# A change to a kernel

A Trainium2 kernel in Tile for eight cores. Each change is traced through the code before it is run; then its result is given, and at the end why.

## The inputs

From the reference program:

~~~python
kernel_name = 'mk_flamingo_gated_d1_seqx_r2_0164e8'
~~~

The reference program's inputs, by name, type and shape, before any split over the cores:

~~~text
x: bfloat16 [4, 2048, 512]
ctx_768: bfloat16 [4, 77, 384]
g_xattn: bfloat16 [1]
g_ffn: bfloat16 [1]
L0_xattn_Wq: bfloat16 [512, 1024]
L0_xattn_Wk: bfloat16 [384, 1024]
L0_xattn_Wv: bfloat16 [384, 1024]
L0_xattn_Wo: bfloat16 [1024, 512]
L0_xattn_bo: bfloat16 [512]
L0_ffn_W: bfloat16 [8, 512, 512]
L0_ffn_b: bfloat16 [8, 512]
L0_ffn_logits: bfloat16 [8]
L0_ffn_u: bfloat16 [8]
~~~

## The kernel

This version passes the check below.

~~~python
import math
from concourse import bass, mybir
from concourse.libnrt import ArmIdentity
from concourse.masks import make_identity
from concourse.kernels.custom_comms.operand import get_peer_info
ACT = mybir.ActivationFunctionType
ALU = mybir.AluOpType
AX = mybir.AxisListType
ENG = mybir.EngineType
BF = mybir.dt.bfloat16
F32 = mybir.dt.float32
U32 = mybir.dt.uint32
H, DH, J = 16, 64, 77
D, CD, ID = 512, 384, 1024
NT = 8
PW = 2 * J
UW = 8 * J
VS = 128 + PW
EPS = 1e-5
SCALE = 0.125
N_ARMS = 128
XG = (2, 2, 4)
HB = 2 * PW
SHARED = (3, 4, 5, 6, 7)
def input_shard_spec():
    return {
        "x": (("core_a", "core_b"), "hbm", None),
        "ctx_768": (("core_a", "core_b"), None, None),
        "L0_xattn_Wq": (None, "hbm"),
        "L0_xattn_Wk": (None, "hbm"),
        "L0_xattn_Wv": (None, "hbm"),
        "L0_xattn_Wo": ("hbm", None),
    }
def _root_table():
    arms = [ArmIdentity(k, n=N_ARMS) for k in range(N_ARMS)]
    return {(a.node_id_4, a.logical): a.pa for a in arms}
def kernel(tc, ins, outs):
    nc = tc.nc
    ins = {k: (v[:] if len(v.shape) == 1 else v[tuple([slice(None)] * len(v.shape))]) for k, v in ins.items()}
    x, ctx = ins["x"], ins["ctx_768"]
    out = outs[0][:, :, :].flatten_outer_dims()
    xin = x.flatten_outer_dims().rearrange("(t p) d -> p t d", p=128)
    roots = _root_table()
    with (
        tc.sbuf_pool(name="const", bufs=1) as cp,
        tc.sbuf_pool(name="stat", bufs=6) as sp,
        tc.sbuf_pool(name="work", bufs=3) as wp,
        tc.psum_pool(name="psS", bufs=2) as psS,
        tc.psum_pool(name="psT", bufs=2) as psT,
        tc.psum_pool(name="psM", bufs=2) as psM,
        tc.collective(replica_groups=[list(range(8))],
                      shared_outs=[(recv := cp.tile([128, 7, NT, D], BF, name="recv"))[:],
                                   (aoth := cp.tile([128, 4, UW + 2], BF, name="aoth"))[:],
                                   (both := cp.tile([128, 5, D], BF, name="both"))[:]], sems=NT + 11) as cc,
        tc.manual_schedule(engines={ENG.PE, ENG.Activation, ENG.DVE, ENG.Pool}),
    ):
        ys = cp.tile([128, NT, D], BF, name="ys")
        x_t = [cp.tile([128, n, D], BF, name=f"xg{i}") for i, n in enumerate(XG)]
        x_sb = [x_t[i][:, j, :] for i, n in enumerate(XG) for j in range(n)]
        ctx_sb = cp.tile([J, CD], BF, name="ctx")
        wk = cp.tile([128, 3, 512], BF, name="wk")
        wq = [cp.tile([128, 4, 256], BF, name=f"wq{i}") for i in range(2)]
        wv = cp.tile([128, 3, 512], BF, name="wv")
        wo = cp.tile([128, 4, D], BF, name="wo")
        wf = cp.tile([128, 4, D], BF, name="wf")
        wfc = cp.tile([128, 4, D], BF, name="wfc")
        bf_bc = cp.tile([128, D], BF, name="bf_bc")
        bo_sb = cp.tile([1, D], BF, name="bo_sb")
        g_sb = cp.tile([128, 2], BF, name="g_sb")
        lu = cp.tile([1, 2, 8], BF, name="lu")
        def xload(i):
            t0 = sum(XG[:i])
            (nc.scalar if i == 2 else nc.sync).dma_start(x_t[i][:], xin[:, t0:t0 + XG[i], :])
        nc.scalar.dma_start(ctx_sb[:], ctx[0])
        nc.scalar.preload_act_table_set("natural_log_exp_and_others")
        nc.scalar.dma_start(lu[:, 0, :], ins["L0_ffn_logits"].unsqueeze(0))
        nc.scalar.dma_start(lu[:, 1, :], ins["L0_ffn_u"].unsqueeze(0))
        for c0, c1 in ((0, 2), (2, 3)):
            nc.sync.dma_start(wk[:, c0:c1, :], ins["L0_xattn_Wk"].rearrange("(c p) n -> p c n", p=128)[:, c0:c1, :])
        for i in range(2):
            nc.sync.dma_start(wq[i][:], ins["L0_xattn_Wq"].rearrange("(c p) n -> p c n", p=128)
                              [:, :, i * 256:(i + 1) * 256])
        nc.sync.dma_start(g_sb[:, 0:1], ins["g_xattn"].partition_broadcast(128))
        nc.sync.dma_start(g_sb[:, 1:2], ins["g_ffn"].partition_broadcast(128))
        xload(0)
        nc.sync.dma_start(wv[:], ins["L0_xattn_Wv"].rearrange("(c p) n -> p c n", p=128))
        nc.sync.dma_start(bo_sb[:], ins["L0_xattn_bo"].unsqueeze(0))
        nc.sync.dma_start(wo[:], ins["L0_xattn_Wo"].rearrange("(c p) n -> p c n", p=128))
        xload(1)
        ident = cp.tile([128, 128], BF, name="ident")
        make_identity(nc, ident[:])
        kbd = cp.tile([128, 4, PW], BF, name="kbd")
        vz = cp.tile([128, 4 * VS], BF, name="vz")
        bown = cp.tile([128, 5, D], BF, name="bown")
        aown = cp.tile([128, 4, UW + 2], BF, name="aown")
        nc.gpsimd.memset(aown[:, :, UW:UW + 2], 1.0)
        ab, bb = [aown, aoth], [bown, both]
        wqT = cp.tile([128, 4, D], BF, name="wqT")
        xTs = [cp.tile([128, 4, 128], BF, name=f"xT{t}") for t in range(NT)]
        ctxT = cp.tile([128, 3, J], BF, name="ctxT")
        warm = cp.tile([128, 512], BF, name="warm")
        nc.vector.memset(warm[:].bitcast(U32), 0)
        epsb = cp.tile([128, 1], F32, name="epsb")
        nc.vector.memset(epsb[:], EPS)
        lnsc = cp.tile([128, 1], F32, name="lnsc")
        nc.vector.memset(lnsc[:], math.log(SCALE))
        nmean = cp.tile([128, 128], BF, name="nmean")
        nc.vector.memset(nmean[:], -1.0 / D)
        nc.vector.memset(kbd[:].bitcast(U32), 0)
        nc.vector.memset(vz[:].bitcast(U32), 0)
        NP = 4
        pbuf = []
        for i in range(NP):
            pb = cp.tile([128, 5 * 128], BF, name=f"pb{i}")
            nc.vector.memset(pb[:, UW:], 0.0)
            if i % 2 == 0:
                nc.vector.memset(pb[:, UW:UW + 1], 1.0)
            pbuf.append(pb)
        bsel = cp.tile([1, 128], BF, name="bsel")
        nc.vector.memset(bsel[:], 0.0)
        th = cp.tile([128, 2], F32, name="th")
        def gates(step):
            if step == 0:
                nc.scalar.activation(th[:], g_sb[:], ACT.Exp, scale=2.0)
                nc.gpsimd.tensor_scalar(th[:], th[:], 1.0, None, ALU.add)
            else:
                nc.vector.reciprocal(th[:], th[:])
                nc.gpsimd.tensor_scalar(th[:], th[:], -2.0, 1.0, ALU.mult, ALU.add)
                r = UW - 4 * 128
                nc.gpsimd.tensor_copy(bsel[:, r:r + 1], th[0:1, 0:1])
        sel = cp.tile([1, 64], F32, name="sel")
        lmax, lsum, gum, z, mx = sel[:, 0:1], sel[:, 1:2], sel[:, 8:16], sel[:, 16:24], sel[:, 24:32]
        ex = sel[:, 32:40]
        idx = cp.tile([1, 8], U32, name="idx")
        def expert(step):
            if step == 0:
                nc.vector.tensor_reduce(lmax, lu[:, 0, :], AX.X, ALU.max)
                nc.gpsimd.tensor_tensor(z, lu[:, 0, :], lmax.to_broadcast([1, 8]), ALU.subtract)
            elif step == 1:
                nc.scalar.activation(gum, lu[:, 1, :], ACT.Ln)
                nc.scalar.activation(ex, z, ACT.Exp)
                nc.scalar.activation(gum, gum, ACT.Ln, scale=-1.0)
            elif step == 2:
                nc.vector.tensor_reduce(lsum, ex, AX.X, ALU.add)
            elif step == 3:
                nc.scalar.activation(lsum, lsum, ACT.Ln)
                nc.gpsimd.tensor_tensor(z, z, lsum.to_broadcast([1, 8]), ALU.subtract)
                nc.gpsimd.tensor_tensor(z, z, gum, ALU.subtract)
            else:
                nc.vector.max(mx, z)
                nc.vector.max_index(idx[:], mx, z)
                e = nc.sync.value_load(idx[0:1, 0:1], min_val=0, max_val=7)
                nc.sync.dma_start(
                    wf[:], ins["L0_ffn_W"][bass.ds(e, 1), :, :].rearrange("o (c p) n -> p (o c) n", p=128))
                nc.sync.dma_start(
                    bf_bc[:], ins["L0_ffn_b"][bass.ds(e, 1), :].rearrange("o d -> (o d)").partition_broadcast(128))
        def warm_up(n):
            ps = psM.tile([128, 512], F32, tag="M", name="warm_ps")
            for _ in range(n):
                nc.tensor.matmul(ps[:], warm[:, 0:128], warm[:], start=True, stop=True)
        def stats(src, ag):
            st = sp.tile([128, 6], F32, tag="bst", name="bst")
            nc.vector.bn_stats(st[:], src)
            nc.vector.bn_aggr(ag, st[:])
        sx = cp.tile([128, NT], F32, name="sx")
        sxx = cp.tile([128, NT], F32, name="sxx")
        rs1 = cp.tile([128, NT], F32, name="rs1")
        junk = cp.tile([128, D], BF, name="junk")
        def ln1_sq(t):
            nc.scalar.activation(junk[:], x_sb[t], ACT.Square, accum_out=sxx[:, t:t + 1])
        def ln1_mean(t):
            s1 = sx[:, t:t + 1]
            nc.scalar.activation(s1, s_ps[t, 0][:, 1, HB:HB + 1], ACT.Square, scale=1.0 / D)
            nc.gpsimd.tensor_scalar(s1, s1, -1.0, EPS, ALU.mult, ALU.add)
        def ln1_rstd(t):
            rs = rs1[:, t:t + 1]
            nc.scalar.activation(rs, sxx[:, t:t + 1], ACT.Ln, bias=sx[:, t:t + 1], scale=1.0 / D)
            nc.scalar.activation(rs, rs, ACT.Exp, bias=lnsc[:], scale=-0.5)
        xT_ps = {}
        def xT(t):
            xT_ps[t] = psT.tile([128, 5, 128], BF, tag="T", name="xT_ps")
            for k in range(4):
                nc.tensor.transpose(xT_ps[t][:, k, :], x_sb[t][:, k * 128:(k + 1) * 128], ident[:])
        def xT_copy(t, eng=nc.scalar.copy):
            eng(xTs[t][:], xT_ps[t][:, 0:4, :])
        wm = cp.tile([128, 4], F32, name="wm")
        wm_ps = psS.tile([128, 2, 512], F32, tag="S", name="wm_ps")
        def wq_mean(j):
            for i in (2 * j, 2 * j + 1):
                for k in range(4):
                    nc.tensor.matmul(wm_ps[:, j, i:i + 1], wq[j][:, k, (i % 2) * 128:(i % 2 + 1) * 128],
                                     nmean[:, 0:1], start=k == 0, stop=k == 3)
            nc.vector.tensor_copy(wm[:, 2 * j:2 * j + 2], wm_ps[:, j, 2 * j:2 * j + 2])
        def wq_t(i):
            dst = wqT[:, i, :].rearrange("p (k r) -> p k r", k=4)
            for k0, k1 in ((0, 2), (2, 4)) if i == 3 else ((0, 4),):
                act = i % 2 and k0 == 0
                pool, tag = (psT, "T") if act else (psM, "M")
                ps = pool.tile([128, 5, 128], BF, tag=tag, name="wT_ps")
                for k in range(k0, k1):
                    nc.tensor.transpose(ps[:, k, :], wq[i // 2][:, k, (i % 2) * 128:(i % 2 + 1) * 128], ident[:])
                if act:
                    lo = nc.scalar.activation(dst[:, k0:k1], ps[:, k0:k1], ACT.Identity, bias=wm[:, i:i + 1])
                else:
                    hi = nc.vector.tensor_scalar(dst[:, k0:k1], ps[:, k0:k1], wm[:, i:i + 1], None, ALU.add)
            if i == 3:
                tc.declare_no_dep(hi.ins, lo.ins, reason="they use different columns")
        def afold(c):
            if c == 2:
                ps = [psM.tile([128, 512], F32, tag="M", name="a_ps") for _ in range(2)]
            else:
                a2 = psS.tile([128, 2, 512], F32, tag="S", name="a_ps")
                ps = [a2[:, 0, :], a2[:, 1, :]]
            for i in range(4):
                nc.tensor.matmul(ps[i // 2][:, (i % 2) * PW:(i % 2 + 1) * PW],
                                 wqT[:, i, c * 128:(c + 1) * 128], kbd[:, i, :], start=True, stop=True)
            lo = nc.scalar.copy(aown[:, c, 0:HB], ps[0][:, 0:HB])
            hi = nc.vector.tensor_copy(aown[:, c, HB:UW], ps[1][:, 0:HB])
            tc.declare_no_dep(hi.ins, lo.ins, reason="they use different banks and columns")
        def ctx_t():
            ct = psT.tile([128, 5, 128], BF, tag="T", name="cT_ps")
            for k in range(3):
                nc.tensor.transpose(ct[:, k, :J], ctx_sb[:, k * 128:(k + 1) * 128], ident[:J, :J])
            nc.vector.tensor_copy(ctxT[:], ct[:, 0:3, :J])
        def proj(w):
            ps = psT.tile([128, 320], F32, tag="T", name="kv_ps")
            for i in range(4):
                for k in range(3):
                    nc.tensor.matmul(ps[:, i * J:(i + 1) * J], w[:, k, i * 128:(i + 1) * 128],
                                     ctxT[:, k, :], start=k == 0, stop=k == 2)
            return ps[:, 0:4 * J].rearrange("p (i j) -> p i j", i=4)
        def kproj():
            src = proj(wk)
            lo = nc.scalar.copy(kbd[0:64, :, 0:J], src[0:64])
            hi = nc.vector.tensor_copy(kbd[64:128, :, J:PW], src[64:128])
            tc.declare_no_dep(hi.ins, lo.ins, reason="they use different partitions")
        def vz_copy(src):
            dst = vz[:].rearrange("p (i w) -> p i w", w=VS)
            lo = nc.scalar.mul(dst[0:64, :, 0:J], src[0:64], th[0:64, 0:1])
            hi = nc.vector.tensor_scalar(dst[64:128, :, J:PW], src[64:128], th[64:128, 0:1], None, ALU.mult)
            tc.declare_no_dep(hi.ins, lo.ins, reason="they use different partitions")
        def bfold(c):
            pool, tag = (psT, "T") if c % 2 else (psM, "M")
            ps = pool.tile([128, 512], F32, tag=tag, name="b_ps")
            prs = [i for i in (c - 1, c) if 0 <= i < 4]
            for n, i in enumerate(prs):
                w0 = i * 256 + (c - i) * 128
                nc.tensor.matmul(ps[:], vz[:, w0:w0 + 128], wo[:, i, :],
                                 start=n == 0, stop=n == len(prs) - 1 and c < 4)
            if c == 4:
                nc.tensor.matmul(ps[:], bsel[:], bo_sb[:], start=False, stop=True)
            if c in (0, 1, 3):
                nc.vector.tensor_copy(bown[:, c, :], ps[:])
            else:
                nc.scalar.copy(bown[:, c, :], ps[:])
        def swap(dst, src, sem):
            for arm in tc.SwitchCoreId([ENG.Pool], n=N_ARMS):
                pi = get_peer_info(arm.pa, roots[(arm.node_id_4, arm.logical ^ 1)])
                cc.remote_dma(dst[:], src[:], remote_sem=sem, pid=pi.peer_pid,
                              routing_id=pi.peer_routing_id, dma_engine_mask=pi.peer_dma_mask)
                back = get_peer_info(roots[(arm.node_id_4, arm.logical ^ 1)], arm.pa)
                cc.wait_inc(sem, bin(back.peer_dma_mask).count("1"), acquire=[dst[:]])
        s_ps, pes, sms, pbs, pts, o_ps, x2s, x2Ts, x2ps = {}, {}, {}, {}, {}, {}, {}, {}, {}
        def s_mm(t, u, ks=range(4)):
            if 0 in ks:
                s_ps[t, u] = psS.tile([128, 2, 512], F32, tag="S", name="s_ps")
            ps = s_ps[t, u]
            for k in ks:
                for b in range(2):
                    n = HB + 1 if (u, b) == (0, 1) else HB
                    nc.tensor.matmul(ps[:, b, 0:n], xTs[t][:, k, :], ab[u][:, k, b * HB:b * HB + n],
                                     start=k == 0, stop=False, skip_group_check=True)
        nms, p_ps = {}, {}
        def s_max(t, u):
            nm = nms[t, u] = sp.tile([128, 8], BF, tag="nm", name="nm")
            sv = s_ps[t, u][:, :, 0:2 * PW]
            nc.vector.tensor_reduce(nm[:], sv.rearrange("p b (h j) -> p b h j", j=J), AX.X, ALU.max,
                                    negate=True)
        def s_sub(t, u):
            for b in range(2):
                nc.tensor.matmul(s_ps[t, u][:, b, 0:2 * PW], ident[:],
                                 nms[t, u][:, 4 * b:4 * b + 4].unsqueeze(2).to_broadcast([128, 4, J]),
                                 start=False, stop=True, skip_group_check=True)
        diffs = {}
        def s_sub_dve(t, u):
            df = diffs[t, u] = wp.tile([128, UW], F32, tag="df", name="df")
            nc.vector.tensor_tensor(df[:].rearrange("p (b h j) -> p b h j", b=2, j=J),
                                    s_ps[t, u][:, :, 0:2 * PW].rearrange("p b (h j) -> p b h j", j=J),
                                    nms[t, u][:].rearrange("p (b h) -> p b h", b=2).unsqueeze(3)
                                    .to_broadcast([128, 2, 4, J]), ALU.add)
        def s_exp(t, u):
            pe = pes[t, u] = wp.tile([128, UW], BF, tag="pe", name="pe")
            if (t, u) in diffs:
                nc.scalar.activation(pe[:], diffs[t, u][:], ACT.Exp, scale=rs1[:, t:t + 1])
                return
            nc.scalar.activation(pe[:].rearrange("p (b n) -> p b n", b=2), s_ps[t, u][:, :, 0:2 * PW],
                                 ACT.Exp, scale=rs1[:, t:t + 1])
        def s_sum(t, u):
            sm = sms[t, u] = sp.tile([128, 8], F32, tag="sm", name="sm")
            nc.vector.tensor_reduce(sm[:], pes[t, u][:].rearrange("p (h j) -> p h j", j=J), AX.X, ALU.add)
        def s_rec(t, u):
            nc.vector.reciprocal(sms[t, u][:], sms[t, u][:])
        def s_norm(t, u):
            pb = pbs[t, u] = pbuf[2 * (t % 2) + u]
            eng = nc.vector if (t, u) in ((0, 1), (NT - 1, 1)) else nc.gpsimd
            n = 5 if (t, u) in ((0, 0), (NT - 1, 1)) or u == 0 and t in SHARED else 8
            lo = eng.tensor_tensor(pb[:, 0:n * J].rearrange("p (h j) -> p h j", j=J),
                                   pes[t, u][:, 0:n * J].rearrange("p (h j) -> p h j", j=J),
                                   sms[t, u][:, 0:n].unsqueeze(2).to_broadcast([128, n, J]), ALU.mult)
            if (t, u) in ((0, 0), (NT - 1, 1)):
                hi = (nc.vector if t == 0 else nc.gpsimd).tensor_tensor(pb[:, n * J:UW].rearrange("p (h j) -> p h j", j=J),
                                             pes[t, u][:, n * J:].rearrange("p (h j) -> p h j", j=J),
                                             sms[t, u][:, n:].unsqueeze(2).to_broadcast([128, 8 - n, J]), ALU.mult)
                tc.declare_no_dep(hi.ins, lo.ins, reason="they use different columns")
                return
            for h in range(n, 8):
                hi = nc.scalar.mul(pb[:, h * J:(h + 1) * J], pes[t, u][:, h * J:(h + 1) * J], sms[t, u][:, h:h + 1])
                tc.declare_no_dep(hi.ins, lo.ins, reason="they use different columns")
        def p_t(t, u):
            pt = psT.tile([128, 5, 128], BF, tag="T", name="pT_ps")
            for c in range(5):
                nc.tensor.transpose(pt[:, c, :], pbs[t, u][:, c * 128:(c + 1) * 128], ident[:])
            p_ps[t, u] = pt
        def p_copy(t, u, eng=nc.scalar.copy):
            pts[t, u] = wp.tile([128, 5, 128], BF, tag="pts", name="pts")
            eng(pts[t, u][:], p_ps[t, u][:])
        def out_last(u, b, cs):
            for c in cs:
                nc.tensor.matmul(o_ps[NT - 1][b][:, 0, 0:256], pts[NT - 1, u][:, c, :],
                                 bb[u][:, c, b * 256:b * 256 + 256], start=False, stop=u == 1 and c == 4,
                                 skip_group_check=True)
        def out_mm(t, u, cs=range(5)):
            if u == 0:
                o_ps[t] = psM.tile([128, 512], F32, tag="M", name="o_ps")
            for c in cs:
                nc.tensor.matmul(o_ps[t][:], pts[t, u][:, c, :], bb[u][:, c, :], start=u == 0 and c == 0,
                                 stop=u == 1 and c == 4)
        r2s, x1bs, f_ps = {}, {}, {}
        def resid(t):
            x2s[t] = wp.tile([128, D], BF, tag="x2", name="x1")
            nc.vector.tensor_tensor(x2s[t][:], o_ps[t][:], x_sb[t], ALU.add)
        ag2 = {}
        def ln2_stats(t):
            ag2[t] = sp.tile([128, 2], F32, tag="bag", name="bag")
            stats(x2s[t][:], ag2[t][:])
        def ln2_rstd(t):
            r = r2s[t] = sp.tile([128, 1], F32, tag="rs", name="rs")
            nc.scalar.activation(r[:], ag2[t][:, 1:2], ACT.Ln, bias=epsb[:])
            nc.scalar.activation(r[:], r[:], ACT.Exp, scale=-0.5)
        def add_bias(t):
            x1bs[t] = wp.tile([128, D], F32, tag="x1b", name="x1b")
            nc.gpsimd.tensor_tensor(x1bs[t][:], x2s[t][:], bf_bc[:], ALU.add)
        def x2_t(t):
            x2ps[t] = psT.tile([128, 5, 128], BF, tag="T", name="x2T_ps")
            for k in range(4):
                nc.tensor.transpose(x2ps[t][:, k, :], x2s[t][:, k * 128:(k + 1) * 128], ident[:])
        def x2_copy(t):
            x2Ts[t] = wp.tile([128, 4, 128], BF, tag="x2T", name="x2T")
            if t == 0:
                nc.vector.tensor_scalar(x2Ts[t][:], x2ps[t][:, 0:4, :], th[:, 1:2], None, ALU.mult)
            elif t < NT - 2:
                nc.scalar.mul(x2Ts[t][:], x2ps[t][:, 0:4, :], th[:, 1:2])
            else:
                nc.scalar.copy(x2Ts[t][:], x2ps[t][:, 0:4, :])
        def ffn_mm(t, ks=range(4)):
            if ks[0] == 0:
                f_ps[t] = psM.tile([128, 512], F32, tag="M", name="f_ps")
            for k in ks:
                nc.tensor.matmul(f_ps[t][:], x2Ts[t][:, k, :], (wfc if t < NT - 2 else wfs)[:, k, :], start=k == 0, stop=k == 3)
        def ffn_add(t):
            nc.vector.scalar_tensor_tensor(ys[:, t, :], f_ps[t][:], r2s[t][:, 0:1], x1bs[t][:], ALU.mult, ALU.add)
        rows = out[1024:, :].rearrange("(s t p) d -> p s t d", s=7, t=NT)
        def send(t):
            pairs = ((1, 2), (4, 6), (2, 4), (6, 8))
            parts = {NT - 3: pairs, NT - 2: pairs, NT - 1: pairs}
            first = {NT - 3: NT - 1, NT - 2: NT + 3, NT - 1: NT + 7}.get(t, t)
            groups = [(lo, hi, cc.sems[first + k]) for k, (lo, hi) in enumerate(parts.get(t, ((1, 8),)))]
            halves = (slice(0, 256), slice(256, 512)) if t == NT - 1 else (slice(0, 512),)
            for arm in tc.SwitchCoreId([ENG.Pool, ENG.SP], n=N_ARMS):
                r = arm.logical % 8
                root = roots[(arm.node_id_4, arm.logical - r)]
                if r:
                    pi = get_peer_info(arm.pa, root)
                    (sem,) = [g[2] for g in groups if g[0] <= r < g[1]]
                    for cols in halves:
                        cc.remote_dma(recv[:, r - 1, t, cols], ys[:, t, cols], remote_sem=sem,
                                      pid=pi.peer_pid, routing_id=pi.peer_routing_id,
                                      dma_engine_mask=pi.peer_dma_mask)
                else:
                    if t == 0:
                        cc.wait_entry_barrier(synchronizes=[recv[:]])
                    nc.sync.dma_start(out[t * 128:(t + 1) * 128, :], ys[:, t, :])
                    for lo, hi, sem in groups:
                        inc = 0
                        for s in range(lo, hi):
                            src = roots[(arm.node_id_4, arm.logical + s)]
                            inc += bin(get_peer_info(src, arm.pa).peer_dma_mask).count("1") * len(halves)
                        cc.wait_inc(sem, inc, acquire=[recv[:, lo - 1:hi - 1, t, :]])
                    for lo, hi, sem in groups:
                        nc.sync.dma_start(rows[:, lo - 1:hi - 1, t, :], recv[:, lo - 1:hi - 1, t, :])
        warm_up(6)
        ctx_t()
        warm_up(1)
        kproj()
        wq_mean(0)
        wq_t(0)
        wq_t(1)
        wq_mean(1)
        wq_t(2)
        wq_t(3)
        xT(0)
        xT_copy(0, nc.vector.tensor_copy)
        gates(0)
        for c in range(3):
            afold(c)
        gates(1)
        kv = proj(wv)
        afold(3)
        vz_copy(kv)
        swap(aoth, aown, cc.sems[NT - 3])
        s_mm(0, 0)
        ln1_mean(0)
        ln1_sq(0)
        ln1_rstd(0)
        xT(1)
        s_max(0, 0)
        xT_copy(1)
        expert(0)
        bfold(0)
        bfold(1)
        bfold(2)
        s_sub(0, 0)
        s_exp(0, 0)
        expert(1)
        s_sum(0, 0)
        s_rec(0, 0)
        s_norm(0, 0)
        expert(2)
        expert(3)
        bfold(3)
        bfold(4)
        swap(both, bown, cc.sems[NT - 2])
        s_mm(0, 1)
        xT(2)
        s_max(0, 1)
        s_sub_dve(0, 1)
        expert(4)
        xT_copy(2, nc.vector.tensor_copy)
        p_t(0, 0)
        p_copy(0, 0)
        s_mm(1, 0)
        s_exp(0, 1)
        s_max(1, 0)
        ln1_sq(1)
        ln1_mean(1)
        xload(2)
        wmean = cp.tile([128, D], BF, name="wmean")
        def wf_mean():
            ps = psM.tile([128, 512], F32, tag="M", name="wf_ps")
            for k in range(4):
                nc.tensor.matmul(ps[:], nmean[:], wf[:, k, :], start=k == 0, stop=k == 3)
            return ps
        def wf_mean_copy(ps):
            nc.vector.tensor_copy(wmean[:], ps[:])
        wfs = cp.tile([128, 4, D], BF, name="wfs")
        def wf_scale(k):
            nc.gpsimd.tensor_scalar(wfs[:, k, :], wfc[:, k, :], th[:, 1:2], None, ALU.mult)
        def wf_center(eng, ks):
            for k in ks:
                eng.tensor_tensor(wfc[:, k, :], wf[:, k, :], wmean[:], ALU.add)
        def do(f, t, *a):
            if 0 <= t < NT:
                f(t, *a)
        def last_resid(t, b):
            cols = slice(b * 256, b * 256 + 256)
            ps = psS.tile([128, 2, 512], F32, tag="S", name="o7_ps")
            o_ps.setdefault(t, []).append(ps)
            nc.tensor.matmul(ps[:, 0, 0:256], ident[:], x_sb[t][:, cols], start=True, stop=False,
                             skip_group_check=True)
        sq2 = cp.tile([128, 2], F32, name="sq2")
        def ln2_sums(t):
            nc.scalar.activation(junk[:], x2s[t][:], ACT.Copy, accum_out=sq2[:, 0:1])
            nc.scalar.activation(sq2[:, 0:1], sq2[:, 0:1], ACT.Square, scale=1.0 / D)
            nc.gpsimd.tensor_scalar(sq2[:, 0:1], sq2[:, 0:1], -1.0, EPS, ALU.mult, ALU.add)
            nc.scalar.activation(junk[:], x2s[t][:], ACT.Square, accum_out=sq2[:, 1:2])
            r = r2s[t] = sp.tile([128, 1], F32, tag="rs", name="rs")
            nc.scalar.activation(r[:], sq2[:, 1:2], ACT.Ln, bias=sq2[:, 0:1], scale=1.0 / D)
            nc.scalar.activation(r[:], r[:], ACT.Exp, scale=-0.5)
        def tail(t):
            x1 = x2s[t] = wp.tile([128, D], BF, tag="x2", name="x1")
            x1b = x1bs[t] = wp.tile([128, D], F32, tag="x1b", name="x1b")
            xt = x2Ts[t] = wp.tile([128, 4, 128], BF, tag="x2T", name="x2T")
            st = cp.tile([128, 2, 6], F32, name="bst7")
            ag2[t] = sp.tile([128, 2], F32, tag="bag", name="bag")
            half = [slice(0, 256), slice(256, 512)]
            out_last(1, 0, range(5))
            nc.scalar.copy(x1[:, half[0]], o_ps[t][0][:, 0, 0:256])
            out_last(1, 1, range(5))
            nc.vector.bn_stats(st[:, 0, :], x1[:, half[0]])
            nc.gpsimd.tensor_tensor(x1b[:, half[0]], x1[:, half[0]], bf_bc[:, half[0]], ALU.add)
            nc.scalar.copy(x1[:, half[1]], o_ps[t][1][:, 0, 0:256])
            fs = [psM.tile([128, 512], F32, tag="M", name="f_ps") for _ in range(2)]
            for b in range(2):
                ps = psT.tile([128, 5, 128], BF, tag="T", name="x2T_ps")
                for k in (2 * b, 2 * b + 1):
                    nc.tensor.transpose(ps[:, k, :], x1[:, k * 128:(k + 1) * 128], ident[:])
                if b:
                    nc.scalar.copy(xt[:, 2:4, :], ps[:, 2:4, :])
                else:
                    nc.vector.tensor_copy(xt[:, 0:2, :], ps[:, 0:2, :])
            nc.vector.bn_stats(st[:, 1, :], x1[:, half[1]])
            nc.vector.bn_aggr(ag2[t][:], st[:])
            nc.gpsimd.tensor_tensor(x1b[:, half[1]], x1[:, half[1]], bf_bc[:, half[1]], ALU.add)
            ln2_rstd(t)
            for ks in ((0, 1), (2, 3)):
                for b in range(2):
                    for k in ks:
                        nc.tensor.matmul(fs[b][:, 0:256], xt[:, k, :], wfs[:, k, half[b]],
                                         start=k == 0, stop=k == 3, skip_group_check=True)
            for b in range(2):
                nc.vector.scalar_tensor_tensor(ys[:, t, half[b]], fs[b][:, 0:256], r2s[t][:, 0:1],
                                               x1b[:, half[b]], ALU.mult, ALU.add)
            send(t)
        s_sum(0, 1)
        s_rec(0, 1)
        s_norm(0, 1)
        out_mm(0, 0)
        ln1_rstd(1)
        s_sub(1, 0)
        s_exp(1, 0)
        xT(3)
        s_mm(1, 1)
        s_sum(1, 0)
        s_rec(1, 0)
        s_norm(1, 0)
        p_t(0, 1)
        p_copy(0, 1)
        s_mm(2, 0)
        s_max(1, 1)
        s_sub_dve(1, 1)
        s_exp(1, 1)
        wps = wf_mean()
        p_t(1, 0)
        wf_mean_copy(wps)
        p_copy(1, 0, nc.vector.tensor_copy)
        ln1_mean(2)
        wf_center(nc.gpsimd, (2, 3))
        s_max(2, 0)
        s_sum(1, 1)
        out_mm(0, 1)
        resid(0)
        s_rec(1, 1)
        s_norm(1, 1)
        xT_copy(3)
        ln1_sq(2)
        ln1_rstd(2)
        nc.scalar.mul(bf_bc[:], bf_bc[:], th[:, 1:2])
        s_sub_dve(2, 0)
        out_mm(1, 0)
        s_mm(2, 1, range(2))
        x2_t(0)
        x2_copy(0)
        s_exp(2, 0)
        s_mm(2, 1, range(2, 4))
        xT(4)
        wf_center(nc.vector, (0, 1))
        s_sum(2, 0)
        s_rec(2, 0)
        s_norm(2, 0)
        add_bias(0)
        ln2_stats(0)
        p_t(1, 1)
        p_copy(1, 1)
        ffn_mm(0)
        xT_copy(4)
        ln1_sq(3)
        ln2_rstd(0)
        s_max(2, 1)
        s_sub_dve(2, 1)
        out_mm(1, 1)
        p_t(2, 0)
        p_copy(2, 0)
        resid(1)
        ffn_add(0)
        send(0)
        s_exp(2, 1)
        for t in range(2, NT - 1):
            s_mm(t + 1, 0, range(1 if t == 3 else 0, 4))
            ln1_mean(t + 1)
            if t > 6:
                resid(t - 1)
            s_sum(t, 1)
            s_rec(t, 1)
            s_norm(t, 1)
            add_bias(t - 1)
            s_max(t + 1, 0)
            s_sub_dve(t + 1, 0)
            if t == 3:
                ffn_add(1)
                send(1)
            ln2_stats(t - 1)
            out_mm(t, 0)
            ln1_rstd(t + 1)
            x2_t(t - 1)
            x2_copy(t - 1)
            s_exp(t + 1, 0)
            do(xT, t + 3)
            s_mm(t + 1, 1)
            s_sum(t + 1, 0)
            s_rec(t + 1, 0)
            p_t(t, 1)
            p_copy(t, 1)
            do(xT_copy, t + 3)
            last = t == NT - 2
            if last:
                ln2_rstd(t - 1)
            s_norm(t + 1, 0)
            if not last:
                ln2_rstd(t - 1)
            if t < 6:
                wf_scale(t - 2)
            ffn_mm(t - 1)
            s_max(t + 1, 1)
            if last:
                out_mm(t, 1)
                s_sub(t + 1, 1)
            else:
                s_sub_dve(t + 1, 1)
            if t > 5:
                ffn_add(t - 1)
                send(t - 1)
            if not last:
                out_mm(t, 1)
            if t == 2:
                s_mm(4, 0, range(1))
            if t < 6:
                resid(t)
            if not 3 <= t <= 5:
                s_exp(t + 1, 1)
            p_t(t + 1, 0)
            if last:
                resid(t)
            p_copy(t + 1, 0, nc.vector.tensor_copy if t == 2 or last else nc.scalar.copy)
            if 3 <= t <= 5:
                ffn_add(t - 1)
                send(t - 1)
                s_exp(t + 1, 1)
            do(ln1_sq, t + 2)
        t = NT - 1
        add_bias(t - 1)
        last_resid(t, 0)
        x2_t(t - 1)
        x2_copy(t - 1)
        last_resid(t, 1)
        for c in range(3):
            for b in range(2):
                out_last(0, b, (c,))
        s_sum(t, 1)
        s_rec(t, 1)
        s_norm(t, 1)
        ln2_sums(t - 1)
        ffn_mm(t - 1, range(3))
        p_t(t, 1)
        p_copy(t, 1, nc.vector.tensor_copy)
        ffn_mm(t - 1, range(3, 4))
        for c in range(3, 5):
            for b in range(2):
                out_last(0, b, (c,))
        ffn_add(t - 1)
        send(t - 1)
        tail(t)
~~~

## The check

Each version is built for the chip and then run in the instruction-level simulator with its race detector on. The run must end, and the outputs must be finite and agree with the reference within bounds. A version can fail by a data race, a semaphore race, a deadlock, NaN or inf, wrong values, a read of memory that it has not written, or a refusal by the build. The simulator fills memory that was never written with NaN and refuses most reads of bytes that still belong to an earlier tile. Tile gives a tile its slot at its first write; tiles of one tag take their slots in the order in which the code first writes them, while other ready work may be reordered; a deadlock over slots is found when the kernel is built.

## Change 1, to the kernel above

~~~diff
--- before.py
+++ after.py
@@ -168,13 +168,16 @@
         junk = cp.tile([128, D], BF, name="junk")
         def ln1_sq(t):
             nc.scalar.activation(junk[:], x_sb[t], ACT.Square, accum_out=sxx[:, t:t + 1])
-        def ln1_mean(t):
+        def ln1_mean(t, after=None):
             s1 = sx[:, t:t + 1]
             nc.scalar.activation(s1, s_ps[t, 0][:, 1, HB:HB + 1], ACT.Square, scale=1.0 / D)
-            nc.gpsimd.tensor_scalar(s1, s1, -1.0, EPS, ALU.mult, ALU.add)
+            if after:
+                after(t)
+            nc.gpsimd.tensor_scalar(s1, sxx[:, t:t + 1], 1.0 / D, s1, ALU.mult, ALU.subtract)
+            nc.gpsimd.tensor_scalar(s1, s1, 0.0, EPS, ALU.max, ALU.add)
         def ln1_rstd(t):
             rs = rs1[:, t:t + 1]
-            nc.scalar.activation(rs, sxx[:, t:t + 1], ACT.Ln, bias=sx[:, t:t + 1], scale=1.0 / D)
+            nc.scalar.activation(rs, sx[:, t:t + 1], ACT.Ln)
             nc.scalar.activation(rs, rs, ACT.Exp, bias=lnsc[:], scale=-0.5)
         xT_ps = {}
         def xT(t):
@@ -419,8 +422,7 @@
         vz_copy(kv)
         swap(aoth, aown, cc.sems[NT - 3])
         s_mm(0, 0)
-        ln1_mean(0)
-        ln1_sq(0)
+        ln1_mean(0, ln1_sq)
         ln1_rstd(0)
         xT(1)
         s_max(0, 0)
@@ -428,10 +430,10 @@
         expert(0)
         bfold(0)
         bfold(1)
-        bfold(2)
         s_sub(0, 0)
         s_exp(0, 0)
         expert(1)
+        bfold(2)
         s_sum(0, 0)
         s_rec(0, 0)
         s_norm(0, 0)
@@ -445,14 +447,13 @@
         s_max(0, 1)
         s_sub_dve(0, 1)
         expert(4)
-        xT_copy(2, nc.vector.tensor_copy)
         p_t(0, 0)
         p_copy(0, 0)
         s_mm(1, 0)
         s_exp(0, 1)
         s_max(1, 0)
-        ln1_sq(1)
-        ln1_mean(1)
+        xT_copy(2, nc.vector.tensor_copy)
+        ln1_mean(1, ln1_sq)
         xload(2)
         wmean = cp.tile([128, D], BF, name="wmean")
         def wf_mean():
@@ -481,10 +482,11 @@
         def ln2_sums(t):
             nc.scalar.activation(junk[:], x2s[t][:], ACT.Copy, accum_out=sq2[:, 0:1])
             nc.scalar.activation(sq2[:, 0:1], sq2[:, 0:1], ACT.Square, scale=1.0 / D)
-            nc.gpsimd.tensor_scalar(sq2[:, 0:1], sq2[:, 0:1], -1.0, EPS, ALU.mult, ALU.add)
             nc.scalar.activation(junk[:], x2s[t][:], ACT.Square, accum_out=sq2[:, 1:2])
+            nc.gpsimd.tensor_scalar(sq2[:, 0:1], sq2[:, 1:2], 1.0 / D, sq2[:, 0:1], ALU.mult, ALU.subtract)
+            nc.gpsimd.tensor_scalar(sq2[:, 0:1], sq2[:, 0:1], 0.0, EPS, ALU.max, ALU.add)
             r = r2s[t] = sp.tile([128, 1], F32, tag="rs", name="rs")
-            nc.scalar.activation(r[:], sq2[:, 1:2], ACT.Ln, bias=sq2[:, 0:1], scale=1.0 / D)
+            nc.scalar.activation(r[:], sq2[:, 0:1], ACT.Ln)
             nc.scalar.activation(r[:], r[:], ACT.Exp, scale=-0.5)
         def tail(t):
             x1 = x2s[t] = wp.tile([128, D], BF, tag="x2", name="x1")
~~~

### Trace

1. The hunks, in order.
   - `ln1_mean(t, after=None)`: the Pool op on `s1` (a column of `sx`) becomes two ops, and the first now reads `sxx[:, t:t + 1]`. A hook may run between the Activation op and the Pool ops.
   - `ln1_rstd`: Ln now reads only `sx[:, t:t + 1]`, with no bias or scale.
   - Prologue: `ln1_mean(0); ln1_sq(0)` becomes `ln1_mean(0, ln1_sq)`.
   - `bfold(2)` (tag M, reads `vz` and `wo`, writes `bown[:, 2]`) moves behind `expert(1)`.
   - `xT_copy(2, ...)` (tag T, DVE) moves behind `s_max(1, 0)`.
   - `ln1_sq(1); ln1_mean(1)` becomes `ln1_mean(1, ln1_sq)`.
   - `ln2_sums`: the same rewrite on `sq2`, with two Pool ops after the second Square.

2. Arithmetic of the new variance. Activation writes s1 = (sum/D)^2. The Pool op `tensor_scalar(s1, sxx[:, t:t + 1], 1.0 / D, s1, ALU.mult, ALU.subtract)` gives sxx/D − mean². The next op clamps at 0 and adds EPS, and Ln then takes var + EPS. Before the change, Ln computed sxx/D + (EPS − mean²). The quantity is the same when both operands are present, and the sign is right.

3. Legality of the operands. Both Pool ops read and write SBUF only (`sx`, `sxx`, `sq2`), so no PSUM operand reaches Pool. The scalar `s1` is a [128, 1] fp32 column on all 128 partitions, and the output overwrites that same column element for element. The second Pool op reads what the first wrote in the same partitions, which are on the same Q7 core; Tile also tracks the dependency through `sx`. Nothing illegal appears.

4. Does `bfold(2)` in its new place upset the M slots? With two buffers, the M order there is afold(2) twice, bfold(0), bfold(2), bfold(4). That order is unchanged. bfold(0) is released by a DVE copy and bfold(2) by `nc.scalar.copy`. bfold(2) needs the second afold(2) slot, which was evacuated long before.
   - PE order is now bfold(0), bfold(1), s_sub(0,0), bfold(2). s_sub waits on s_max(0,0), which stands on DVE ahead of the bown 0 and 1 copies and depends only on s_mm(0,0).
   - Activation order is s_exp(0,0), the three expert(1) ops, then the `bown[:, 2]` copy. The expert(1) ops wait on Pool's `z`, issued in expert(0).
   - `swap(both, bown, ...)` still follows bfold(4), so all five `bown` chunks are written before it in program order.
   No cycle results.

5. Does the later `xT_copy(2)` starve the T slots? The T order is xT(1), bfold(1), bfold(3), xT(2), p_t(0,0), xT(3). xT(2) takes bfold(1)'s slot and p_t(0,0) takes bfold(3)'s, freed by DVE's copy of bown 3.
   - p_t(0,0) needs only s_norm(0,0), and p_copy(0,0) frees its slot on Activation.
   - The next T user is xT(3). The moved copy precedes it in code.
   - The moved copy sits on DVE behind s_max(1,0), which waits on s_mm(1,0). That matmul reads `xTs[1]` and the S slot released by s_exp(0,0); neither needs xT_copy(2).
   - `xTs[2]` is first read in s_mm(2,0), after the copy.
   The T and DVE waits close.

6. Is `sxx[:, t]` written before each new read in `ln1_mean(t)`? The reads are run by hand.
   - t=0: `ln1_mean(0, ln1_sq)`. The hook runs `ln1_sq(0)` before the Pool ops, so column 0 is written first.
   - t=1: `ln1_mean(1, ln1_sq)` does the same for column 1, and x_sb[1] comes from xload(0).
   - t=2: the code reads `p_copy(1, 0, nc.vector.tensor_copy)`, `ln1_mean(2)`, `wf_center(nc.gpsimd, (2, 3))`, and only after resid(0), s_norm(1,1) and xT_copy(3) come `ln1_sq(2)` and `ln1_rstd(2)`. No hunk touches these lines. Here `after` is None, so the first Pool op reads `sxx[:, 2:3]` at once.
   - t=3: `ln1_sq(3)` stands ahead of the loop, next to `xT_copy(4)`, and `ln1_mean(3)` is in the trip t=2. Written first.
   - t=4: `do(ln1_sq, t + 2)` at the end of trip 2 writes column 4, and trip 3 calls `ln1_mean(4)`. Written first.
   - t=7: trip 5 ends with ln1_sq(7), and trip 6 calls `ln1_mean(7)`. Written first.
   So t=2 is the one place left to settle.

7. Could any other write supply column 2 of `sxx`? `sxx = cp.tile([128, NT], F32, name="sxx")` has no memset. Its only writer is `accum_out=sxx[:, t:t + 1]` in `ln1_sq(t)`, one column per call. Before `ln1_mean(2)`, only ln1_sq(0) and ln1_sq(1) have been traced. The tile has its slot from the first write, but bytes 8 to 11 of each partition's row have never been written. Can scheduling put ln1_sq(2) first? Pool and Activation are in the manual schedule, and Tile derives dependencies from program order: the later write of column 2 is a write-after-read against the Pool op, so it is made to wait for that read. The read therefore meets unwritten bytes on every schedule. In the old code the Pool op touched only `s1`, and `sxx` was first read in `ln1_rstd(2)`, after ln1_sq(2).

8. What would follow numerically? The unwritten column holds NaN, so sxx/D − mean² is NaN at the first Pool op. Whether the max with 0.0 passes NaN on or returns 0.0 is a matter the Trainium skill does not say. Either way `ln1_rstd(2)` would not get the variance of tile 2; with 0.0 the scale would be about 1/sqrt(EPS) × 0.125. The read itself comes before these effects.

9. `ln2_sums(NT - 2)`: Activation writes `sq2[:, 0:1]` by accum_out and squares it, then Square with accum_out writes `sq2[:, 1:2]`. Both Pool ops and the Ln follow in the code. Every column is written before its read, so this site is sound.

10. Weighing. The slot and order moves of steps 4 and 5 close, as do the arithmetic and `ln2_sums`. The fault of steps 6 and 7 is certain on every schedule: the Pool op of `ln1_mean(2)` reads `sxx[:, 2:3]` before `ln1_sq(2)` writes it. The expected failure is the read of never-written memory; NaN or wrong values would only come downstream of it.

Verdict before the run: it reads memory that it has not written, or goes out of bounds (chance of passing: 3 in 100).

### Result

The version read memory that it had not written, or went out of bounds.

~~~text
concourse.bass_interp.WorkerFailure: Worker process crashed during simulation: 1 (exit code 1), 2 (exit code 1), 3 (exit code 1), 4 (exit code 1), 5 (exit code 1), 6 (exit code 1), 7 (exit code 1), 8 (exit code 1)
Worker 1 raised RuntimeError: Attempt to read data for sbuf tensor sxx_197 (id: 53) accessed memory that's uninitialized
(The other workers' errors are in this exception's `raised`, and on stderr.)
~~~

## Trying a fix

Steps 6 and 7 found it. The message names tensor `sxx` (printed as `sxx_197`, id 53), and all workers 1 to 8 crashed; the uninitialized bytes are column 2, read by the first Pool op of `ln1_mean(2)`. The repair must put `ln1_sq(2)` before that op, as the hook does for tiles 0 and 1.

~~~diff
--- before.py
+++ after.py
@@ -546,5 +546,5 @@
         wf_mean_copy(wps)
         p_copy(1, 0, nc.vector.tensor_copy)
-        ln1_mean(2)
+        ln1_mean(2, ln1_sq)
         wf_center(nc.gpsimd, (2, 3))
         s_max(2, 0)
@@ -555,5 +555,4 @@
         s_norm(1, 1)
         xT_copy(3)
-        ln1_sq(2)
         ln1_rstd(2)
         nc.scalar.mul(bf_bc[:], bf_bc[:], th[:, 1:2])
~~~

The hook writes `sxx[:, 2:3]` on Activation before Pool reads it; columns 3 to 7 already have their writer first. The square needs only `x_sb[2]`, loaded by `xload(1)`, and `junk`, which Activation alone writes, so it opens no wait cycle. Tile and slot orders stay as traced. The remaining risk is a fault that the first one hid, in the moved `bfold(2)` and `xT_copy(2)` or in `ln2_sums`; their order closes by hand. Chance of passing: 93 in 100.

The patched version passed the check.

The pass confirms that column 2 of `sxx` was the only fault that this check sees; the patched version was not run on a chip. The patch cures it and keeps the whole change. It gives up the place of `ln1_sq(2)` behind `xT_copy(3)`: Activation now runs the square earlier, and Pool waits for it before `wf_center(nc.gpsimd, (2, 3))`. Putting a plain `ln1_sq(2)` ahead of the bare `ln1_mean(2)` would also order the two.

## Why change 1 failed

The rule comes from the code: a column of `sxx` must be written before it is read, and `sxx` has no memset, so each column depends on its own `ln1_sq(t)` call. Before the change the same order was safe: `ln1_mean` did not touch `sxx`, and `ln1_rstd(2)`, the first reader of that column, followed the square. On a chip (not run) the op would presumably take whatever bytes lie there as the sum of squares, and tile 2 could get a wrong scale.

The trace in hindsight. The forecast was right, by the right cause. Steps 6 and 7 decided it: the walk over the columns found t=2, and the search for another writer found none. The walk leaves out t=5 and t=6, which are written first as well, by `do(ln1_sq, t + 2)` in trips 3 and 4. Step 4 says "The expert(1) ops wait on Pool's `z`"; of the three ops only `nc.scalar.activation(ex, z, ACT.Exp)` reads `z`, and the other two work on `lu` and `gum`. Its "depends only on s_mm(0,0)" leaves out the Activation op of `ln1_mean(0)`, which reads bank 1 of the same PSUM tile before `s_max(0, 0)` and which Tile orders against it; that op itself waits only on `s_mm(0, 0)`. Both leave the conclusion of step 4 intact. The patched version keeps the slot moves of steps 4 and 5 and the `ln2_sums` rewrite of step 9, so its pass settles those for the simulator. Step 8's doubt, whether the max passes NaN on, stays open.

To carry over. When a helper gains a read of a buffer that another helper fills, check at every call site, column by column, that the filling call comes first, including the call sites the diff leaves alone.
